# A change to a kernel

A Trainium2 kernel in Tile for eight cores. Each change is traced through the code before it is run; then its result is given, and at the end why.

## The inputs

From the reference program:

~~~python
kernel_name = 'mk_adaln_ffn_d1_seqx_r4_2a9412'
~~~

The reference program's inputs, by name, type and shape, before any split over the cores:

~~~text
x: bfloat16 [2, 1024, 256]
cond_512: bfloat16 [2, 128]
L0_cond_down_project: bfloat16 [256, 64]
L0_cond_down_gamma: bfloat16 [128, 64]
L0_cond_down_beta: bfloat16 [128, 64]
L0_cond_up_project: bfloat16 [64, 256]
L0_cond_up_gamma: bfloat16 [128, 256]
L0_cond_up_beta: bfloat16 [128, 256]
L0_ffn_w1: bfloat16 [1024, 256]
L0_ffn_b1: bfloat16 [1024]
L0_ffn_w2: bfloat16 [256, 1024]
L0_ffn_b2: bfloat16 [256]
~~~

## The kernel

This version passes the check below.

~~~python
from concourse import mybir
from concourse.libnrt import CoreAddress, get_dma_mask_from_physical, logical_to_physical_core_id
F32 = mybir.dt.float32
BF16 = mybir.dt.bfloat16
F16 = mybir.dt.float16
I16 = mybir.dt.int16
ALU = mybir.AluOpType
ACTF = mybir.ActivationFunctionType
AX = mybir.AxisListType
MAGIC = 1536.0
EPS = 1e-5
AFLOOR = 1e-5 * (1e-5 ** 0.5)
GROUPS = [[range(0, 1), range(1, 3), range(3, 7), range(7, 8)], [range(0, 3), range(3, 5), range(5, 7), range(7, 8)]]
HALVES = (1, 2, 3, 4)
CORES = ("core_a", "core_b", "hbm")
def input_shard_spec():
    return {
        "x": ("core_a", ("core_b", "hbm"), None),
        "cond_512": ("core_a", None),
        "L0_ffn_w1": (CORES, None),
        "L0_ffn_w2": (None, CORES),
    }
def engines_to_rank0(base, rank):
    dst = logical_to_physical_core_id(base)
    src = logical_to_physical_core_id(base + rank)
    return CoreAddress.from_physical(dst), get_dma_mask_from_physical(src, dst)
def kernel(tc, ins, outs):
    nc = tc.nc
    out = outs[0]
    with (
        tc.sbuf_pool(name="const", bufs=1) as cp,
        tc.psum_pool(name="ptp", bufs=2) as ptp,
        tc.psum_pool(name="psm", bufs=2) as psm,
        tc.psum_pool(name="ph", bufs=4) as ph,
    ):
        def sb(shape, dt, name):
            return cp.tile(shape, dt, name=name)
        x_sb = sb([128, 2, 256], BF16, "x_sb")
        w1 = sb([128, 256], BF16, "w1")
        w2 = sb([128, 2, 128], BF16, "w2")
        cond = sb([128, 1], BF16, "cond")
        gd = sb([128, 2, 64], BF16, "gd")
        gu = sb([128, 2, 256], BF16, "gu")
        pd = sb([128, 2, 64], BF16, "pd")
        pu = sb([128, 256], BF16, "pu")
        b1 = sb([128, 1024], BF16, "b1")
        b2 = sb([128, 256], BF16, "b2")
        ident = sb([128, 128], BF16, "ident")
        ident16 = sb([128, 128], F16, "ident16")
        ident127 = sb([128, 128], BF16, "ident127")
        wabs = sb([128, 256], BF16, "wabs")
        act127 = sb([128, 2, 128], BF16, "act127")
        avg = sb([128, 128], F32, "avg")
        half = sb([128, 2], F32, "half")
        warm = sb([128, 256], BF16, "warm")
        tiny = sb([128, 2], F32, "tiny")
        condb = sb([128, 128], BF16, "condb")
        cond2 = sb([128, 192], BF16, "cond2")
        wd = sb([128, 2, 128], BF16, "wd")
        dbb = sb([128, 128], BF16, "dbb")
        wu = sb([128, 256], BF16, "wu")
        xT = sb([128, 2, 256], BF16, "xT")
        xs = sb([128, 256], BF16, "xs")
        act = sb([128, 256], BF16, "act")
        junk = sb([128, 256], BF16, "junk")
        part = sb([128, 3], F32, "part")
        parts = [sb([128, 8, 1], F32, f"parts{k}") for k in range(2)]
        mean = sb([128, 6], F32, "mean")
        wr = [sb([128, 256], BF16, f"wr{k}") for k in range(2)]
        wn = [sb([128, 256], BF16, f"wn{k}") for k in range(2)]
        wq = [sb([128, 256], BF16, f"wq{k}") for k in range(2)]
        wp = sb([128, 256], BF16, "wp")
        w1T = sb([128, 8, 2, 128], BF16, "w1T")
        w2T = sb([128, 8, 256], BF16, "w2T")
        every = [[sb([128, len(ranks), 256], BF16, f"every{t}{ranks[0]}") for ranks in GROUPS[t]] for t in range(2)]
        st = [sb([128, 8], F32, f"st{t}") for t in range(2)]
        sg = [sb([128, 9], F32, f"sg{t}") for t in range(2)]
        q16 = [sb([128, 256], F16, f"q16{t}") for t in range(2)]
        qT0 = [sb([128, 128], BF16, f"qT0{c}") for c in range(2)]
        qT1 = sb([128, 256], BF16, "qT1")
        dg = [sb([128, 128], BF16, f"dg{t}") for t in range(2)]
        g = [sb([128, 1026], F32, f"g{t}") for t in range(2)]
        jy = sb([128, 257], F32, "jy")
        jg = sb([128, 1025], F32, "jg")
        g16 = [sb([128, 1024], F16, f"g16{t}") for t in range(2)]
        gT = [sb([128, 1024], BF16, f"gT{t}") for t in range(2)]
        xb = [sb([128, 256], F32, f"xb{t}") for t in range(2)]
        outv = out[:, :, :].rearrange("b (r p t) d -> p (b r) t d", r=4, p=128, t=2)
        with (
            tc.collective(replica_groups=[list(range(8))], sems=8,
                          shared_outs=[parts[0][:], parts[1][:], w1T[:], w2T[:], *(e[:] for pair in every for e in pair)]) as cc,
            tc.manual_schedule(),
        ):
            nc.sync.dma_start(w1[:], ins["L0_ffn_w1"][:, :])
            nc.sync.dma_start(x_sb[:], ins["x"][0].rearrange("(p t) d -> p t d", t=2))
            nc.sync.dma_start(cond[:], ins["cond_512"].rearrange("o c -> c o"))
            nc.sync.dma_start(gd[:, 0, :], ins["L0_cond_down_gamma"][:, :])
            nc.sync.dma_start(pd[:], ins["L0_cond_down_project"].rearrange("(t p) h -> p t h", p=128))
            nc.sync.dma_start(gd[:, 1, :], ins["L0_cond_down_beta"][:, :])
            nc.sync.dma_start(w2[:], ins["L0_ffn_w2"].rearrange("(t p) f -> p t f", p=128))
            nc.vector.memset(tiny[:], 0.0)
            nc.vector.memset(ident[:], 1.0)
            nc.gpsimd.affine_select(
                out=ident[:], in_=ident[:], compare_op=ALU.is_equal, fill=0.0, base=0,
                pattern=[[-1, 128]], channel_multiplier=1,
            )
            nc.gpsimd.dma_start(gu[:, 1, :], ins["L0_cond_up_beta"][:, :])
            nc.gpsimd.dma_start(gu[:, 0, :], ins["L0_cond_up_gamma"][:, :])
            nc.gpsimd.dma_start(pu[0:64, :], ins["L0_cond_up_project"][:, :])
            nc.scalar.activation(tiny[:, 0:1], tiny[:, 1:2], ACTF.Gelu)
            nc.vector.memset(warm[:], 0.0)
            nc.vector.memset(cond2[:], 0.0)
            nc.vector.memset(pu[64:128, :], 1.0)
            nc.vector.memset(avg[:], 0.5 / 262144.0)
            nc.vector.memset(half[:, 0:1], 0.5)
            nc.vector.memset(half[:, 1:2], -0.5)
            for t in range(2):
                nc.vector.memset(g[t][:, 0:1], 32.0 * EPS ** 0.5)
                nc.vector.memset(g[t][:, 1025:1026], AFLOOR)
            pg_g, pg_b, pu_gb, pys = (ph.tile([128, 512], F32, tag="h", name=f"e{i}") for i in range(4))
            py = [psm.tile([128, 512], F32, tag="sm", name=f"py{t}") for t in range(2)]
            for t in range(2):
                nc.vector.memset(py[t][:, 0:1], 16.0 * EPS ** 0.5)
                nc.vector.memset(py[t][:, 257:258], AFLOOR)
            nc.vector.memset(pys[:, 0:1], 16.0 * EPS ** 0.5)
            fill = pg_b
            def filler(n, w=256):
                for _ in range(n):
                    nc.tensor.matmul(fill[:, 256:256 + w], warm[:, 0:128], warm[:, 0:w], start=True, stop=True)
            def group_sem(t, k):
                return cc.sems[4 + k if t else (None, 0, 1, 3)[k]]
            def sums_out(k, more=0, tiles=()):
                inc = cc.remote_dma_broadcast_einops(parts[k][:], part[:, 2 * k:2 * k + 1], remote_sem=cc.sems[k], repeat="R p f -> S p R f")
                cc.wait_inc(cc.sems[k], inc + more, acquire=[parts[k][:], *tiles])
            filler(7)
            nc.scalar.activation(junk[:], w1[:], ACTF.Abs, accum_out=part[:, 0:1])
            sums_out(0)
            nc.gpsimd.dma_start(b2[:], ins["L0_ffn_b2"][:].unsqueeze(0).to_broadcast([128, 256]))
            nc.vector.tensor_copy(ident16[:], ident[:])
            nc.vector.tensor_scalar(ident127[:], ident[:], 127.0, None, op0=ALU.mult)
            ptw = ptp.tile([128, 1024], BF16, tag="tp", name="ptw")
            for c in range(2):
                nc.tensor.transpose(ptw[:, c * 128:(c + 1) * 128], w1[:, c * 128:(c + 1) * 128], ident[:])
            nc.scalar.activation(wabs[:], ptw[:, 0:256], ACTF.Abs)
            filler(1)
            ptx = ptp.tile([128, 1024], BF16, tag="tp", name="ptx")
            for t in range(2):
                for c in range(2):
                    nc.tensor.transpose(ptx[:, c * 256 + t * 128:c * 256 + t * 128 + 128],
                                        x_sb[:, t, c * 128:(c + 1) * 128], ident[:])
            nc.vector.tensor_copy(condb[:], cond[:].to_broadcast([128, 128]))
            nc.vector.memset(b1[:, 0:1], 0.0)
            nc.sync.dma_start(b1[:], ins["L0_ffn_b1"][:].unsqueeze(0).to_broadcast([128, 1024]))
            nc.vector.scalar_tensor_tensor(wr[0][:], wabs[:], 0.5 * EPS, ptw[:, 0:256], op0=ALU.is_gt, op1=ALU.mult)
            nc.vector.tensor_reduce(mean[:, 0:1], parts[0][:].rearrange("p r o -> p (r o)"), AX.X, ALU.add)
            nc.scalar.copy(cond2[:, 64:128], cond[:].to_broadcast([128, 64]))
            nc.vector.tensor_copy(xT[:].rearrange("p c t -> p (c t)"), ptx[:, 0:512])
            nc.gpsimd.tensor_add(xs[:], xT[:, 0, :], xT[:, 1, :])
            nc.tensor.matmul(py[0][:, 1:257], ident[:], x_sb[:, 0, :], start=True, stop=False)
            nc.tensor.matmul(pg_g[:, 0:64], condb[:], gd[:, 0, :], start=True, stop=True)
            filler(1)
            for c in range(2):
                nc.vector.tensor_mul(wd[:, c, :].rearrange("p (k h) -> p k h", k=2), pd[:, c, :].unsqueeze(1).to_broadcast([128, 2, 64]),
                                     pg_g[:, 0:64].unsqueeze(1).to_broadcast([128, 2, 64]))
            ptqs = [None, None]
            def thresh(k):
                nc.vector.tensor_scalar(mean[:, 2 + k:3 + k], mean[:, 1:2] if k else pm[:, 0:1], 0.5 * EPS, None, op0=ALU.max)
            pm = ptp.tile([128, 512], F32, tag="tp", name="pm")
            nc.tensor.matmul(pm[:, 0:1], avg[:], mean[:, 0:1], start=True, stop=True)
            nc.tensor.matmul(pg_b[:, 0:64], condb[:], gd[:, 1, :], start=True, stop=True)
            nc.scalar.copy(dbb[:].rearrange("p (k h) -> p k h", k=2), pg_b[:, 0:64].unsqueeze(1).to_broadcast([128, 2, 64]))
            pdn = [ptp.tile([128, 512], F32, tag="tp", name="pdn"), pg_g[:, 128:384]]
            def down(c, t):
                cols = slice(t * 128, (t + 1) * 128)
                w, x = (wd[:, c, :], xT[:, c, cols]) if c < 2 else (dbb[:], xs[:, cols])
                nc.tensor.matmul(pdn[t][:, 0:128], w, x, start=(c == 0), stop=(c == 2))
            nc.tensor.matmul(pu_gb[:, 0:256], cond2[:, 0:128], gu[:, 1, :], start=True, stop=False)
            down(0, 0)
            down(1, 0)
            nc.tensor.matmul(pu_gb[:, 0:256], cond2[:, 64:192], gu[:, 0, :], start=False, stop=True)
            down(2, 0)
            for c in range(3):
                down(c, 1)
            nc.scalar.activation(act[:, 0:128], pdn[0][:, 0:128], ACTF.Relu)
            nc.scalar.activation(junk[:], w2[:].rearrange("p t f -> p (t f)"), ACTF.Abs, accum_out=part[:, 1:2])
            nc.scalar.activation(act[:, 128:256], pdn[1][:, 0:128], ACTF.Relu)
            nc.tensor.matmul(pys[:, 1:257], ident[:], x_sb[:, 0, :], start=True, stop=False)
            nc.tensor.matmul(py[1][:, 1:257], ident[:], x_sb[:, 1, :], start=True, stop=False)
            nc.vector.tensor_scalar(wn[0][:], wr[0][:], -1.0, pm[:, 0:1], op0=ALU.mult, op1=ALU.is_gt)
            nc.vector.scalar_tensor_tensor(wq[0][:], wr[0][:], pm[:, 0:1], wn[0][:], op0=ALU.is_gt, op1=ALU.subtract)
            nc.vector.tensor_mul(wu[:], pu[:], pu_gb[:, 0:256])
            thresh(0)
            nc.vector.memset(pu_gb[:, 0:1], 16.0 * EPS ** 0.5)
            for i, k in enumerate((128.0, -1.0)):
                nc.vector.tensor_scalar(act127[:, i, :], act[:, 0:128], k, None, op0=ALU.mult)
            nc.vector.reciprocal(mean[:, 4:5], mean[:, 2:3])
            p127 = [pg_b[:, 128:256], pg_g[:, 384:512]]
            inc = cc.remote_dma_broadcast_einops(w1T[:].rearrange("p r c f -> p r (c f)"), wq[0][:], remote_sem=cc.sems[1], repeat="R p f -> S p R f")
            def y_mm(t, dst):
                nc.tensor.matmul(dst[:, 1:257], act[:, t * 128:(t + 1) * 128], wu[:], start=False, stop=True)
            def y_sq(t, src):
                nc.scalar.activation(jy[:], src[:, 0:257], ACTF.Square, scale=(1.0 if t else 127.0) / 32.0, accum_out=st[t][:, 1:2])
            def y_max(t):
                nc.vector.tensor_reduce(st[t][:, 0:1], py[t][:, 1:258], AX.X, ALU.max, apply_absolute_value=True)
            def y_quant(t):
                if t:
                    y_max(t)
                    nc.vector.tensor_scalar(qT0[0][:], ptqs[0][0][:, 0:128], MAGIC, None, op0=ALU.subtract)
                    nc.vector.tensor_scalar(st[t][:, 7:8], st[t][:, 0:1], 1.0 / 127.0, None, op0=ALU.mult)
                    y_dg(0)
                nc.vector.reciprocal(st[t][:, 2:3], st[t][:, 7:8] if t else st[t][:, 0:1])
                if t:
                    nc.vector.tensor_reduce(mean[:, 1:2], parts[1][:].rearrange("p r o -> p (r o)"), AX.X, ALU.add)
                    y_inv(0)
                    thresh(1)
                    nc.scalar.activation(q16[t][:], py[t][:, 1:257], ACTF.Copy, scale=st[t][:, 2:3], bias=MAGIC)
                else:
                    nc.vector.tensor_scalar(q16[t][:, 0:128], p127[0], st[t][:, 2:3], MAGIC, op0=ALU.mult, op1=ALU.add)
                    nc.scalar.activation(q16[t][:, 128:256], p127[1], ACTF.Copy, scale=st[t][:, 2:3], bias=MAGIC)
            def y_scale(t):
                nc.gpsimd.tensor_tensor(st[t][:, 4:5], st[t][:, 1:2], half[:, 0:1], ALU.pow)
                nc.gpsimd.tensor_scalar(st[t][:, 6:7], st[t][:, 2:3], st[t][:, 4:5], mean[:, 4:5], op0=ALU.mult, op1=ALU.mult)
            def y_trans(t):
                ptq = [ptp.tile([128, 1024], F16, tag="tp", name="ptq")]
                ptq.append(ptq[0] if t else ph.tile([128, 1024], F16, tag="h", name="ptqb"))
                for c in range(2):
                    nc.tensor.transpose(ptq[c][:, c * 128:(c + 1) * 128], q16[t][:, c * 128:(c + 1) * 128], ident16[:])
                    if t == 0 and c == 1:
                        nc.tensor.matmul(fill[:, 256:257], warm[:, 0:128], w1T[:, 0, 0, 0:1], start=True, stop=True)
                ptqs[t] = ptq
                if t == 0:
                    nc.scalar.activation(qT0[1][:], ptq[1][:, 128:256], ACTF.Copy, bias=-MAGIC)
                else:
                    nc.vector.tensor_scalar(qT1[:], ptq[0][:, 0:256], MAGIC, None, op0=ALU.subtract)
            def y_dg(t):
                nc.vector.tensor_scalar(dg[t][:], ident[:], st[t][:, 6:7], None, op0=ALU.mult)
            def y_inv(t):
                nc.vector.reciprocal(st[t][:, 5:6], st[t][:, 6:7])
            y_mm(0, py[0])
            y_mm(0, pys)
            psum2 = pu_gb[:, 300:301]
            nc.tensor.matmul(psum2, avg[:], part[:, 1:2], start=True, stop=True)
            ptw = ptp.tile([128, 1024], BF16, tag="tp", name="ptw")
            for c in range(2):
                cols = slice(c * 128, (c + 1) * 128)
                nc.tensor.matmul(p127[c], ident127[:], x_sb[:, 0, cols], start=True, stop=False)
                for i in range(2):
                    nc.tensor.matmul(p127[c], act127[:, i, :], wu[:, cols], start=False, stop=(i == 1))
            y_mm(1, py[1])
            y_max(0)
            nc.vector.tensor_copy(part[:, 2:3], psum2)
            sums_out(1, inc, [w1T[:]])
            nc.tensor.matmul(pu_gb[:, 1:257], ident[:], x_sb[:, 1, :], start=True, stop=False)
            y_mm(1, pu_gb)
            for c in range(2):
                nc.tensor.transpose(ptw[:, c * 128:(c + 1) * 128], w2[:, c, :], ident[:])
            y_sq(0, pys)
            y_quant(0)
            y_sq(1, pu_gb)
            y_scale(0)
            y_trans(0)
            nc.scalar.copy(wr[1][:], ptw[:, 0:256])
            y_quant(1)
            nc.vector.tensor_scalar(wn[1][:], wr[1][:], -1.0, mean[:, 3:4], op0=ALU.mult, op1=ALU.is_gt)
            nc.vector.tensor_scalar(wp[:], wr[1][:], mean[:, 3:4], None, op0=ALU.is_gt)
            y_scale(1)
            h = [[(0, 4), (4, 6), (6, 8)], [(0, 4), (4, 8)]]
            h = [[(lo, hi, (psm if lo == 6 else ph).tile([128, 512], F32, tag="sm" if lo == 6 else "h", name=f"h{t}{lo}")) for lo, hi in h[t]] for t in range(2)]
            def mm1(t, n, parts=(0, 1, 2)):
                lo, hi, po = h[t][n]
                s = po[:, 0:(hi - lo) * 128]
                for c in parts:
                    if c < 2:
                        nc.tensor.matmul(s, qT1[:, c * 128:(c + 1) * 128] if t else qT0[c][:], w1T[:, lo:hi, c, :],
                                         start=(c == 0), stop=False)
                    else:
                        nc.tensor.matmul(s, dg[t][:], b1[:, lo * 128:hi * 128], start=False, stop=True)
            mm1(0, 0)
            mm1(0, 1, (0, 1))
            y_trans(1)
            y_dg(1)
            y_inv(1)
            mm1(0, 1, (2,))
            mm1(0, 2)
            nc.gpsimd.tensor_tensor(xb[0][:], x_sb[:, 0, :], b2[:], ALU.add)
            nc.gpsimd.tensor_tensor(wq[1][:], wp[:], wn[1][:], ALU.subtract)
            inc = cc.remote_dma_broadcast_einops(w2T[:], wq[1][:], remote_sem=cc.sems[2], repeat="R p f -> S p R f")
            cc.wait_inc(cc.sems[2], inc, acquire=[w2T[:]])
            nc.gpsimd.tensor_tensor(xb[1][:], x_sb[:, 1, :], b2[:], ALU.add)
            mm1(1, 0)
            mm1(1, 1)
            def gelu(t, n):
                lo, hi, po = h[t][n]
                nc.scalar.activation(g[t][:, 1 + lo * 128:1 + hi * 128], po[:, 0:(hi - lo) * 128], ACTF.Gelu, scale=st[t][:, 5:6])
            def gmax(t, n, between=()):
                s = slice(1 + n * 512, n * 512 + 513 + n)
                nc.vector.tensor_reduce(sg[t][:, n:n + 1], g[t][:, s], AX.X, ALU.max, apply_absolute_value=True)
                if n == 1:
                    for f in between[:1]:
                        f()
                    nc.vector.tensor_scalar(sg[t][:, 7:8], sg[t][:, 1:2], sg[t][:, 0:1], 1.0 / 127.0, op0=ALU.max, op1=ALU.mult)
                    for f in between[1:]:
                        f()
                    nc.vector.reciprocal(sg[t][:, 2:3], sg[t][:, 7:8])
            def gsq(t, lo=0, hi=1025, col=3):
                nc.scalar.activation(jg[:, lo:hi], g[t][:, lo:hi], ACTF.Square, scale=1.0 / 64.0, accum_out=sg[t][:, col:col + 1])
            def grms(t):
                if t == 0:
                    nc.gpsimd.tensor_tensor(sg[t][:, 3:4], sg[t][:, 3:4], sg[t][:, 4:5], ALU.add)
                nc.gpsimd.tensor_tensor(sg[t][:, 5:6], sg[t][:, 3:4], half[:, 1:2], ALU.pow)
            def gscale(t):
                eng = nc.vector if t else nc.gpsimd
                eng.tensor_scalar(sg[t][:, 6:7], sg[t][:, 7:8], sg[t][:, 5:6], mean[:, 3:4], op0=ALU.mult, op1=ALU.mult)
            def gquant(t, n, eng, w=512):
                o, i = g16[t][:, n * w:(n + 1) * w], g[t][:, 1 + n * w:1 + (n + 1) * w]
                if eng is nc.scalar:
                    nc.scalar.activation(o, i, ACTF.Copy, scale=sg[t][:, 2:3], bias=MAGIC)
                else:
                    eng.tensor_scalar(o, i, sg[t][:, 2:3], MAGIC, op0=ALU.mult, op1=ALU.add)
            def gtrans(t, n, w=512):
                if w != 256:
                    pt = ptp.tile([128, 1024], F16, tag="tp", name="ptg")
                else:
                    pt = ph.tile([128, 1024], F16, tag="h", name="ptg")
                for c in range(0, w, 128):
                    nc.tensor.transpose(pt[:, c:c + 128], g16[t][:, n * w + c:n * w + c + 128], ident16[:])
                return pt
            def gevac(t, n, pt, eng, w=512):
                s = slice(n * w, (n + 1) * w)
                if eng is nc.scalar:
                    nc.scalar.activation(gT[t][:, s], pt, ACTF.Copy, bias=-MAGIC)
                else:
                    nc.vector.tensor_scalar(gT[t][:, s], pt, MAGIC, None, op0=ALU.subtract)
            def mm2(t, pos, order):
                for i, (k, c) in enumerate(order):
                    cols, po = pos[k]
                    nc.tensor.matmul(po[:, cols], gT[t][:, c * 128:(c + 1) * 128], w2T[:, c, cols],
                                     start=all(q != k for q, _ in order[:i]), stop=all(q != k for q, _ in order[i + 1:]))
            def combine(t, pos):
                for cols, po in pos:
                    own = every[t][0][:, 0, cols]
                    nc.vector.scalar_tensor_tensor(own, po[:, cols], sg[t][:, 6:7], xb[t][:, cols], op0=ALU.mult, op1=ALU.add)
            def send(t, pos):
                engines = [mybir.EngineType.Pool] + ([mybir.EngineType.SP] if t else [])
                for arm in tc.SwitchCoreId(engines, n=128):
                    rank = arm.logical % 8
                    base = arm.logical - rank
                    pieces = [cols for cols, _ in pos] if rank in HALVES else [slice(0, 256)]
                    for k, ranks in enumerate(GROUPS[t]):
                        if rank and rank in ranks:
                            dst, mask = engines_to_rank0(base, rank)
                            for cols in pieces:
                                cc.remote_dma(every[t][k][:, ranks.index(rank), cols], every[t][0][:, 0, cols], remote_sem=group_sem(t, k),
                                              pid=dst.pnc, routing_id=dst.rid, dma_engine_mask=mask, local_sem=cc.sems[0])
                    if t and rank:
                        cc.wait_inc(cc.sems[0], (1 + len(pieces)) * mask.bit_count(), acquire_for_writing=[e[0][:, 0, :] for e in every], block_collective=True)
                    elif t:
                        for u in range(2):
                            for k, ranks in enumerate(GROUPS[u]):
                                total = sum((2 if u and j in HALVES else 1) * engines_to_rank0(base, j)[1].bit_count() for j in ranks if j)
                                if total:
                                    cc.wait_inc(group_sem(u, k), total, acquire=[every[u][k][:]])
                                nc.sync.dma_start(outv[:, ranks.start:ranks[-1] + 1:ranks.step, u, :], every[u][k][:])
            gelu(0, 0)
            gelu(0, 1)
            gelu(0, 2)
            gmax(0, 0)
            gmax(0, 1)
            gsq(0, 0, 513, 3)
            gelu(1, 0)
            gelu(1, 1)
            gsq(0, 513, 1025, 4)
            gquant(0, 0, nc.vector)
            gquant(0, 1, nc.gpsimd)
            nc.gpsimd.tensor_tensor(mean[:, 5:6], parts[0][:, 0, :], parts[1][:, 0, :], ALU.add)
            nc.gpsimd.tensor_tensor(junk[:, 0:1], w1T[:, 0, 0, 0:1], w2T[:, 0, 0:1], ALU.add)
            grms(0)
            gscale(0)
            t0a = gtrans(0, 0)
            t0b, t0c = gtrans(0, 2, 256), gtrans(0, 3, 256)
            gmax(1, 0)
            for n in range(3):
                gevac(0, n, (t0a, t0b)[n // 2][:, n % 2 * 256:n % 2 * 256 + 256], nc.scalar, 256)
            gmax(1, 1, (lambda: gevac(0, 6, t0c[:, 0:128], nc.vector, 128), lambda: gevac(0, 7, t0c[:, 128:256], nc.vector, 128)))
            po0 = [(slice(0, 256), psm.tile([128, 512], F32, tag="sm", name="po"))]
            mm2(0, po0, [(0, c) for c in range(8)])
            gsq(1)
            chunks = (0, 2, 1, 3)
            gquant(1, 0, nc.vector, 256)
            nc.vector.tensor_copy(sg[0][:, 1:2], sg[0][:, 6:7])
            gquant(1, 2, nc.gpsimd, 256)
            gquant(1, 1, nc.vector, 256)
            gquant(1, 3, nc.gpsimd, 256)
            combine(0, po0)
            t1 = {n: gtrans(1, n, 256) for n in chunks[:3]}
            t1a, t1b = gtrans(1, 6, 128), gtrans(1, 7, 128)
            grms(1)
            send(0, po0)
            for n, eng in zip(chunks, (nc.scalar, nc.scalar, nc.vector)):
                gevac(1, n, t1[n][:, 0:256], eng, 256)
            gevac(1, 6, t1a[:, 0:128], nc.scalar, 128)
            gevac(1, 7, t1b[:, 0:128], nc.vector, 128)
            gscale(1)
            po1 = [(slice(0, 128), psm.tile([128, 512], F32, tag="sm", name="po")),
                   (slice(128, 256), ph.tile([128, 512], F32, tag="h", name="po"))]
            mm2(1, po1, [(0, 0), (0, 1), (1, 0), (1, 1)] + [(k, c) for k in range(2) for c in range(2, 8)])
            combine(1, po1)
            send(1, po1)
~~~

## The check

Each version is built for the chip and then run in the instruction-level simulator with its race detector on. The run must end, and the outputs must be finite and agree with the reference within bounds. A version can fail by a data race, a semaphore race, a deadlock, NaN or inf, wrong values, a read of memory that it has not written, or a refusal by the build. The simulator fills memory that was never written with NaN and refuses most reads of bytes that still belong to an earlier tile. Tile gives a tile its slot at its first write; tiles of one tag take their slots in the order in which the code first writes them, while other ready work may be reordered; a deadlock over slots is found when the kernel is built. The race detector takes semaphore waits and drains, with what follows from them, as order. Queue order serves between TensorE's matmuls and transposes, except in the row-tile case below; on another engine it does not order a compute instruction's write after an earlier compute instruction's read, whatever the distance. It also counts as data races, when nothing orders them, two engines on one PSUM bank and 32-partition quadrant, reads included; two matmuls from different row tiles of one tiling mode into one bank and quadrant; and two Pool instructions in which different Q7 cores both read or both write the same 16 partitions, the cores being counted from each operand's start partition. A wait on an engine's compute instruction covers its earlier compute instructions. Most reads of SBUF or PSUM bytes last written under another tensor's name are refused, padding included.

## Change 1, to the kernel above

~~~diff
--- before.py
+++ after.py
@@ -87,7 +87,7 @@
         xb = [sb([128, 256], F32, f"xb{t}") for t in range(2)]
         outv = out[:, :, :].rearrange("b (r p t) d -> p (b r) t d", r=4, p=128, t=2)
         with (
-            tc.collective(replica_groups=[list(range(8))], sems=8,
+            tc.collective(replica_groups=[list(range(8))], sems=7,
                           shared_outs=[parts[0][:], parts[1][:], w1T[:], w2T[:], *(e[:] for pair in every for e in pair)]) as cc,
             tc.manual_schedule(),
         ):
@@ -128,7 +128,7 @@
                 for _ in range(n):
                     nc.tensor.matmul(fill[:, 256:256 + w], warm[:, 0:128], warm[:, 0:w], start=True, stop=True)
             def group_sem(t, k):
-                return cc.sems[4 + k if t else (None, 0, 1, 3)[k]]
+                return cc.sems[3 + k if t else k - 1]
             def sums_out(k, more=0, tiles=()):
                 inc = cc.remote_dma_broadcast_einops(parts[k][:], part[:, 2 * k:2 * k + 1], remote_sem=cc.sems[k], repeat="R p f -> S p R f")
                 cc.wait_inc(cc.sems[k], inc + more, acquire=[parts[k][:], *tiles])
@@ -387,7 +387,7 @@
             gsq(1)
             chunks = (0, 2, 1, 3)
             gquant(1, 0, nc.vector, 256)
-            nc.vector.tensor_copy(sg[0][:, 1:2], sg[0][:, 6:7])
+            nc.vector.memset(sg[0][:, 5:6], 0.0)
             gquant(1, 2, nc.gpsimd, 256)
             gquant(1, 1, nc.vector, 256)
             gquant(1, 3, nc.gpsimd, 256)
~~~

### Trace

1. The diff, hunk by hunk.
 - `sems=8` becomes `sems=7`: the collective has semaphores 0 to 6.
 - `group_sem` returns `cc.sems[3 + k if t else k - 1]`. For t=1, k=0..3 gives 3, 4, 5, 6 (formerly 4 to 7). For t=0, k=0..3 gives -1, 0, 1, 2 (formerly None, 0, 1, 3).
 - The Vector copy of `sg[0][:, 6:7]` into column 1 becomes `nc.vector.memset(sg[0][:, 5:6], 0.0)`, in SBUF, fp32, [128,1].

2. Index range. The highest index used is 3+3=6, which exists among seven. Does index -1 pick `sems[6]` by accident? `GROUPS[0][0]` is `range(0, 1)`. The sender line `if rank and rank in ranks` excludes rank 0. At the receiver the sum is over `j in ranks if j`, so the total is 0 and `if total:` skips the wait. `group_sem(0, 0)` is never called.

3. Semaphores for t=1. Indices 3 to 6 serve ranks 1-2, 3-4, 5-6 and 7. The other uses in the kernel are `sems[0]` and `sems[1]` in `sums_out`, `sems[1]` for `w1T`, `sems[2]` for `w2T`, and `sems[0]` as `local_sem`. Index 3 was taken by t=0, k=3 before, and that now moves to 2. Indices 3 to 6 therefore have one use each.

4. Semaphores for t=0, k=1: `sems[0]`, ranks 1 and 2. Could their increments meet rank 0's wait in `sums_out(0)`? That wait acquires `parts[0]`, which feeds `mean[:, 0:1]`, `pm`, `wq[0]` and rank 0's `w1T` broadcast. A rank sends y only after waiting on `sems[1]` for all of `w1T`, rank 0's part included. The chain orders rank 0's wait before the send.

5. t=0, k=2: `sems[1]`, ranks 3 to 6. Rank 0's wait on it acquires `parts[1]` and `w1T`. The sums feed `mean[:, 1:2]`, `thresh(1)`, `wn[1]` and `wp`, then `wq[1]`, then rank 0's `w2T` broadcast. A sender needs all of `w2T` for `mm2(0, ...)`, so it has received something rank 0 issued after that wait. This one is ordered as well.

6. t=0, k=3: `sems[2]`, rank 7 alone. The earlier use of `sems[2]` is `remote_dma_broadcast_einops(w2T[:], wq[1][:], remote_sem=cc.sems[2], ...)` followed by `cc.wait_inc(cc.sems[2], inc, acquire=[w2T[:]])`. Does anything that rank 0 issues after this wait have to reach rank 7 before rank 7 runs `send(0, po0)`? After the `w2T` wait the kernel has only the two sends, and both go toward rank 0. Rank 0 broadcasts nothing more.

7. The schedule by hand. Rank 3 broadcasts its `w2T` slice to all ranks, and the copy to rank 7 lands while the copy to rank 0 is still in flight. Rank 7 has its full `inc` on its own `sems[2]`, runs `mm2`, `combine` and `send(0, po0)`, and its remote DMA adds `mask.bit_count()` to rank 0's `sems[2]`. Rank 0 may still be below `inc` there. Those increments can replace rank 3's missing ones, and the wait that acquires `w2T` can pass with a slice missing. The Trainium skill's DMA page gives the same arithmetic: with two DMAs in flight on one semaphore, the later one's completions can fill the earlier one's count.

8. Does a slow path on rank 7 close it? The gelu, quantisation and `mm2` work takes time, but time is not an order. Rank 7's receipt of `w2T` proves that every peer issued its broadcast, not that every copy reached rank 0, nor that rank 0 passed its wait. Rank 0's later wait `group_sem(0, 3)` comes after its `w2T` wait, but that orders rank 0 only. The two kinds of increment can meet one wait.

9. The memset. Column 5 of `sg[0]` is written by Pool in `grms(0)` and read by Pool in `gscale(0)`. The Vector memset is a write after a Pool read of the same bytes, and the tracked dependency puts a wait on `gscale(0)`. Later readers of `sg[0]`: `combine(0)` uses column 6, and `gquant(0, ...)` used column 2 earlier. Column 5 has no later reader, and column 1 no longer gets the copy, nor is it read after `gmax(0, 1)`. `combine(0)` keeps its own dependency on `gscale(0)` for column 6. A Vector memset of fp32 in SBUF is legal.

10. Weighing. Indices, the t=1 semaphores and the memset close. The `sems[2]` sharing remains open: rank 7's send is unordered with rank 0's `w2T` wait. That holds structurally whatever the timing, so a detector that follows waits should report it, ahead of any wrong value. The forecast is a semaphore race.

Verdict before the run: it fails with a semaphore race (chance of passing: 5 in 100).

### Result

The version failed with a semaphore race.

~~~text
concourse.bass_interp.WorkerRaceCondition: Worker process crashed during simulation: 1 (exit code 1)
Worker 1 raised bass_rust.SemaphoreRace: core 7 (I-426) increments semaphore 103:collective_2_88 from 16 to 24 and is ordered neither after Pool's earlier waits for it nor after every update those waits counted: on hardware it may be what one of them saw instead.
~~~

## Trying a fix

Step 7 found it: core 7 is rank 7, `collective_2` is `sems[2]`, 16 is the `w2T` count and the step to 24 its send. The repair must supply an ordered slot; grouping rank 7 with ranks 3 to 6 on `sems[1]` keeps seven semaphores.

~~~diff
--- before.py
+++ after.py
@@ -11,5 +11,5 @@
 EPS = 1e-5
 AFLOOR = 1e-5 * (1e-5 ** 0.5)
-GROUPS = [[range(0, 1), range(1, 3), range(3, 7), range(7, 8)], [range(0, 3), range(3, 5), range(5, 7), range(7, 8)]]
+GROUPS = [[range(0, 1), range(1, 3), range(3, 8)], [range(0, 3), range(3, 5), range(5, 7), range(7, 8)]]
 HALVES = (1, 2, 3, 4)
 CORES = ("core_a", "core_b", "hbm")
~~~

Rank 7's first send needs rank 0's `w2T` slice, which rank 0 broadcasts after the `sems[1]` wait through `parts[1]`, so step 5 covers rank 7 too. One wait counts ranks 3 to 7 together. The five-slot tile keeps the total space, and the output slice becomes 3 to 8. The new risks are a hidden second race, perhaps on the moved second-half slots, or a fault of the memset; both look closed. Chance of passing: 91 in 100.

The patched version passed the check.

The run confirms that the regrouping closes the race with all seven semaphores and the memset kept; the patched version was not run on a chip. The patch cures the fault: rank 7's first increment moves to a slot where it is ordered. It gives up the separate wait and store for rank 7's first half, which now go with those of ranks 3 to 6. Merging the last two groups of `GROUPS[1]` would free a slot instead, which `group_sem` would then have to give to rank 7's first send; that was not run.

## Why change 1 failed

The rule is the message's: an increment must be ordered after the receiver's earlier waits on that semaphore, or after every update that those waits counted. Before the change, the tuple `(None, 0, 1, 3)` gave rank 7's first send a slot of its own, so no earlier wait could meet its increment.

On a chip harm is possible, not only an objection by the checker: the DMA skill page says two DMAs in flight on one semaphore can fill each other's count, so rank 0 could read `w2T` with a slice missing. That is not run; here the count was already 16 when rank 7's increment landed.

The trace in hindsight. Steps 6 to 8 decided it, and the run of the failing version bears them out.

Step 9 holds: the patched version keeps the memset, so the doubt about it is settled for the check.

The patched version also keeps the sharing of `sems[0]` and `sems[1]` that steps 4 and 5 close, and the argument of step 5 extends to rank 7. Its t=1 slots 3 to 6 stand as step 3 counted them.

To carry over. When collective semaphores are packed into fewer slots, check for each shared slot that every remote sender's later increment is ordered after the receiver's earlier wait, or after every update that the wait counted. Something that the receiver issued after the wait, and that the sender needs, gives that order; here the `w2T` exchange, the last before the gather to rank 0, has no such reply.
